# A change to a kernel

A Trainium2 kernel in Tile for eight cores. Each change is traced through the code before it is run; then its result is given, and at the end why.

## The inputs

From the reference program:

~~~python
kernel_name = 'mk_conv_preact_d1_conv_nchw512_98533f'
_drawn_inputs = setup_float32
def setup_float32(seed: int = 0):
    np.random.seed(seed)
    _w = jnp.asarray
    def _rec_inputs():
        import jax
        import jax.numpy as jnp
        _gk = jax.random.key(0)
        x = -0.000125 + 0.9999 * jax.random.normal(jax.random.fold_in(_gk, 1), (16, 512, 64, 64), jnp.float32)
        return x
    x = _rec_inputs()
    def _L0_conv_setup():
        import jax, jax.numpy as jnp
        import numpy as np
        B, C, H, W = (16, 512, 64, 64)
        D = C // 8
        key = jax.random.key(0)
        ks = jax.random.split(key, 8)
        s = 0.02
        x = jax.random.normal(ks[0], (B, C, H, W), dtype=jnp.float32)
        Wq = jax.random.normal(ks[1], (D, C), dtype=jnp.float32) * s
        bq = jnp.zeros((D,), dtype=jnp.float32)
        Wk = jax.random.normal(ks[2], (D, C), dtype=jnp.float32) * s
        bk = jnp.zeros((D,), dtype=jnp.float32)
        Wv = jax.random.normal(ks[3], (C, C), dtype=jnp.float32) * s
        bv = jnp.zeros((C,), dtype=jnp.float32)
        gamma = jnp.full((1,), 0.5, dtype=jnp.float32)
        return {'x': x, 'Wq': Wq, 'bq': bq, 'Wk': Wk, 'bk': bk, 'Wv': Wv, 'bv': bv, 'gamma': gamma}
    _L0_conv_all = _L0_conv_setup()
    _L0_conv_in = {k: v for k, v in _L0_conv_all.items() if k in ('Wq', 'bq', 'Wk', 'bk', 'Wv', 'bv', 'gamma', )}
    del _L0_conv_all
    return {
        "x": x,
        "L0_conv_Wq": _L0_conv_in["Wq"],
        "L0_conv_bq": _L0_conv_in["bq"],
        "L0_conv_Wk": _L0_conv_in["Wk"],
        "L0_conv_bk": _L0_conv_in["bk"],
        "L0_conv_Wv": _L0_conv_in["Wv"],
        "L0_conv_bv": _L0_conv_in["bv"],
        "L0_conv_gamma": _L0_conv_in["gamma"],
    }
def setup_float32(seed=0):
    import zlib
    import numpy as np
    out = dict(_drawn_inputs(seed))
    spreads = {'L0_conv_bq': (0.0, 0.1), 'L0_conv_bk': (0.0, 0.1), 'L0_conv_bv': (0.0, 0.1)}
    factors = {}
    for name, (base, spread) in spreads.items():
        noise = np.random.default_rng([zlib.crc32(name.encode()), seed]).standard_normal(out[name].shape)
        drawn = base * np.exp(spread * noise) if base else spread * noise
        out[name] = jnp.asarray(drawn.astype(out[name].dtype))
    for name, factor in factors.items():
        out[name] = (out[name] * factor).astype(out[name].dtype)
    return out
def setup_inputs():
    return {k: jnp.asarray(v).astype(jnp.bfloat16) for k, v in setup_float32(0).items()}
~~~

## The kernel

This version passes the check below.

~~~python
import numpy as np
from concourse import bass, mybir
from concourse.libnrt import logical_to_physical_core_id
from concourse.replica_groups import PhysicalAddress
from concourse.kernels.custom_comms.operand import get_peer_info
ET = mybir.EngineType
ALU = mybir.AluOpType
AF = mybir.ActivationFunctionType
AX = mybir.AxisListType
BF = mybir.dt.bfloat16
F32 = mybir.dt.float32
DEPTH = 3
AHEAD = 4
TW = 514
SGROUPS = [[0], [1], [2, 3], [4, 5], [6, 7, 8, 9], [10, 11, 12, 13, 14, 15]]
TGROUPS = [[0], [1], [2, 3], [4, 5], [6, 7], [8, 9], [10, 11], [12, 13], [14, 15]]
def input_shard_spec():
    return {"x": (None, None, ("core_a", "core_b", "hbm"), None)}
def peer(arm, r):
    tgt = logical_to_physical_core_id(
        arm.logical - arm.logical % 8 + r, arm.node_id_4, trn_type="TRN2"
    )
    return get_peer_info(arm.pa, PhysicalAddress.from_phys(tgt, node_id=arm.node_id_4))
def one_engine(mask):
    return mask & -mask
def kernel(tc, ins, outs):
    nc = tc.nc
    x, out = ins["x"], outs[0]
    xi = x[:].rearrange("b (q c) h w -> b c q (h w)", c=128)
    o = out[:].rearrange("b (q c) h w -> b c q (h w)", c=128)
    cgrp = np.arange(128)[:, None] // 16 == np.arange(8)[None, :]
    ident_d = nc.inline_tensor(np.eye(128, dtype=np.float32), name="ident_c")
    gi_d = nc.inline_tensor((cgrp / 128.0).astype(np.float32), name="gi_c")
    ge_d = nc.inline_tensor(np.ascontiguousarray(cgrp.T).astype(np.float32), name="ge_c")
    ind_d = nc.inline_tensor(np.tile(np.eye(8), (16, 1)).astype(np.float32), name="ind_c")
    with (
        tc.sbuf_pool(name="const", bufs=1) as const,
        tc.sbuf_pool(name="xp", bufs=1) as xp,
        tc.sbuf_pool(name="ringp", bufs=1) as ringp,
        tc.sbuf_pool(name="vtp", bufs=1) as vtp,
        tc.sbuf_pool(name="stp", bufs=1) as stp,
        tc.sbuf_pool(name="small", bufs=2) as small,
        tc.sbuf_pool(name="xhp", bufs=3) as xhp,
        tc.sbuf_pool(name="qp", bufs=6) as qp,
        tc.sbuf_pool(name="xtp", bufs=2) as xtp,
        tc.sbuf_pool(name="msg", bufs=1) as msg,
        tc.psum_pool(name="ptp", bufs=2) as ptp,
        tc.psum_pool(name="pk", bufs=1) as pk,
        tc.psum_pool(name="pt", bufs=1) as pt,
        tc.psum_pool(name="psm", bufs=1) as psm,
        tc.psum_pool(name="pmm", bufs=3) as pmm,
        tc.manual_schedule(),
    ):
        xs = [xp.tile([128, 4, 512], BF, name=f"x{b}") for b in range(16)]
        ring = [[ringp.tile([128, 4, 512], BF, name=f"ring{d}_{r}") for r in range(1, 8)] for d in range(DEPTH)]
        vts = [vtp.tile([128, len(g), TW], BF, name=f"vt{i}") for i, g in enumerate(TGROUPS)]
        evs = [stp.tile([8, 8, len(g) * 8], F32, name=f"ev{i}") for i, g in enumerate(SGROUPS)]
        ap1 = stp.tile([128, 16, 4], F32, name="ap1")
        ab = stp.tile([128, 16, 4, 2], F32, name="ab")
        wqT = const.tile([128, 4, 128], BF, name="wqT")
        wkT = const.tile([128, 4, 64], BF, name="wkT")
        wvT = const.tile([128, 4, 512], BF, name="wvT")
        wqk = xhp.tile([128, 4, 512], BF, name="xh")[:, 0, :]
        bq = const.tile([128, 1], F32, name="bq")
        bkb = const.tile([128, 64], F32, name="bkb")
        bv = const.tile([1, 512], BF, name="bv")
        gam = const.tile([128, 1], F32, name="gam")
        ident = const.tile([128, 128], BF, name="ident")
        gi = const.tile([128, 8], F32, name="gi")
        ge = const.tile([8, 128], F32, name="ge")
        ind = const.tile([128, 8], BF, name="ind")
        ones = const.tile([128, 1], BF, name="ones")
        wv = xhp.tile([128, 4, 512], BF, name="xh")
        def load(*bs):
            for b in bs:
                nc.sync.keepalive_nop([nc.sync.lower_ap(xs[b - 2][:])])
                nc.sync.dma_start(out=xs[b][:], in_=xi[b])
        def gate(ap):
            nc.sync.clobber_nop([nc.sync.lower_ap(ap)])
        for q in range(4):
            nc.sync.dma_start(out=xs[0][:, q, :], in_=xi[0][:, q, :])
        nc.sync.dma_start(out=xs[1][:], in_=xi[1])
        nc.gpsimd.dma_start(ident[:], ident_d[:])
        nc.gpsimd.dma_start(ind[:], ind_d[:])
        nc.scalar.dma_start(out=gi[:], in_=gi_d[:])
        nc.scalar.dma_start(out=ge[:], in_=ge_d[:])
        nc.scalar.dma_start(out=wqk[0:64, :], in_=ins["L0_conv_Wq"][:, :])
        nc.scalar.dma_start(out=wqk[64:128, :], in_=ins["L0_conv_Wk"][:, :])
        nc.gpsimd.dma_start(bkb[:], ins["L0_conv_bk"][:].rearrange("(u d) -> u d", u=1).broadcast_to([128, 64]))
        nc.vector.memset(bq[:], 0.0)
        nc.vector.memset(wqT[:], 0.0)
        nc.vector.memset(ones[:], 1.0)
        nc.gpsimd.dma_start(bq[0:64, :], ins["L0_conv_bq"][:].rearrange("(d u) -> d u", u=1))
        nc.gpsimd.dma_start(gam[:], ins["L0_conv_gamma"][:].rearrange("(d u) -> d u", u=1).broadcast_to([128, 1]))
        nc.gpsimd.dma_start(bv[:], ins["L0_conv_bv"][:].rearrange("(u c) -> u c", u=1))
        shared = [t[:] for d in ring for t in d] + [t[:] for t in vts] + [t[:] for t in evs]
        nsem = 7 * DEPTH + 3 + len(SGROUPS) + 2 * len(TGROUPS) + 48
        with tc.collective(replica_groups=[list(range(8))], sems=nsem, shared_outs=shared) as cc:
            sems = list(cc.sems)
            arrive = [[sems.pop() for r in range(7)] for d in range(DEPTH)]
            credit = [sems.pop() for _ in range(3)]
            ssem = [sems.pop() for _ in SGROUPS]
            tsem = [sems.pop() for _ in TGROUPS]
            vsem = [sems.pop() for _ in TGROUPS]
            ysent = [[sems.pop() for _ in range(2)] for _ in range(16)]
            csent = [sems.pop() for _ in range(16)]
            xh, qt, tmsg = {}, {}, {}
            def weights():
                pw = ptp.tile([128, 2, 512], BF, name="tp")
                for cb in range(4):
                    nc.tensor.transpose(pw[:, 0, cb * 128:(cb + 1) * 128], wqk[:, cb * 128:(cb + 1) * 128], ident[:])
                pv = pw[:, 0, :].rearrange("p (a b) -> p a b", a=4)
                nc.scalar.copy(wkT[:], pv[:, :, 64:128])
                nc.scalar.copy(wqT[:, :, 0:64], pv[:, :, 0:64])
            def weights_v():
                for cp in range(2):
                    pw = ptp.tile([128, 2, 512], BF, name="tp")
                    for u in range(2):
                        cb = cp * 2 + u
                        for ob in range(4):
                            nc.tensor.transpose(pw[:, u, ob * 128:(ob + 1) * 128], wv[:, ob, cb * 128:(cb + 1) * 128], ident[:])
                    nc.scalar.copy(wvT[:, cp * 2:cp * 2 + 2, :], pw[:])
            gof = {b: (i, g.index(b)) for i, g in enumerate(SGROUPS) for b in g}
            mvs = {}
            def st(b):
                i, k = gof[b]
                if k == 0:
                    mvs[i] = msg.tile([128, 6, 4, 2], F32, name="mv")
                mv = mvs[i]
                bst = small.tile([128, 4, 6], F32, name="bst")
                for cb in range(4):
                    nc.vector.bn_stats(bst[:, cb, :], xs[b][:, cb, :])
                for cb in range(4):
                    nc.vector.bn_aggr(mv[:, k, cb, :], bst[:, cb, :])
            def s_send(i):
                n = len(SGROUPS[i])
                mv = mvs[i][:, 0:n]
                sq = msg.tile([128, 6, 4], F32, name="sq")[:, 0:n]
                nc.vector.tensor_tensor(sq[:], mv[:, :, :, 0], mv[:, :, :, 0], ALU.mult)
                nc.vector.tensor_tensor(mv[:, :, :, 1], mv[:, :, :, 1], sq[:], ALU.add)
                ps = psm.tile([128, 512], F32, name="sm")
                nc.tensor.matmul(ps[0:8, 0:8 * n], gi[:], mv.rearrange("p a b c -> p (a b c)"), start=True, stop=True)
                sm = msg.tile([8, 48], F32, name="sm")[:, 0:8 * n]
                nc.vector.tensor_copy(sm[:], ps[0:8, 0:8 * n])
                inc = cc.remote_dma_broadcast_einops(evs[i][:], sm[:], remote_sem=ssem[i], repeat="R p f -> S p R f")
                cc.wait_inc(ssem[i], inc, acquire=[evs[i][:]])
            def stage_a(i):
                g = SGROUPS[i]
                n = len(g)
                red = msg.tile([8, 48], F32, name="red")[:, 0:8 * n]
                nc.vector.tensor_reduce(red[:], evs[i][:].rearrange("p r f -> p f r"), AX.X, ALU.add)
                ps = psm.tile([128, 512], F32, name="sm")
                nc.tensor.matmul(ps[:, 0:8 * n], ge[:], red[:], start=True, stop=True)
                st = msg.tile([128, 6, 4, 2], F32, name="st")[:, 0:n]
                nc.vector.tensor_copy(st[:].rearrange("p a b c -> p (a b c)"), ps[:, 0:8 * n])
                av = ab[:, g[0]:g[0] + n]
                var = msg.tile([128, 6, 4], F32, name="var")[:, 0:n]
                nc.vector.tensor_tensor(var[:], st[:, :, :, 0], st[:, :, :, 0], ALU.mult)
                nc.vector.tensor_tensor(var[:], st[:, :, :, 1], var[:], ALU.subtract)
                nc.vector.tensor_scalar(var[:], var[:], 0.0, 1e-5, ALU.max, ALU.add)
                nc.scalar.activation(var[:], var[:], AF.Sqrt)
                nc.vector.reciprocal(av[:, :, :, 0], var[:])
                nc.vector.scalar_tensor_tensor(av[:, :, :, 1], st[:, :, :, 0], -1.0, av[:, :, :, 0], ALU.mult, ALU.mult)
                nc.vector.tensor_scalar(ap1[:, g[0]:g[0] + n], av[:, :, :, 0], 1.0, None, ALU.add)
            tof = {b: (i, g.index(b)) for i, g in enumerate(TGROUPS) for b in g}
            kps, kts, xTs = {}, {}, {}
            def xh_(b):
                h = xh[b] = xhp.tile([128, 4, 512], BF, name="xh")
                for cb in range(4):
                    nc.vector.tensor_scalar(h[:, cb, :], xs[b][:, cb, :], ab[:, b, cb, 0:1], ab[:, b, cb, 1:2], ALU.mult, ALU.add)
            def kt_(b):
                h = xh[b]
                kp = kps[b] = pk.tile([128, 4 * 64 + 1], F32, name="kp")
                for j in range(4):
                    for cb in range(4):
                        nc.tensor.matmul(kp[:, j * 64:(j + 1) * 64], h[:, cb, j * 128:(j + 1) * 128], wkT[:, cb, :], start=cb == 0, stop=cb == 3)
                kt = kts[b] = xtp.tile([128, 4, 64], BF, name="kt")
                nc.vector.tensor_tensor(
                    kt[:], kp[:, 0:256].rearrange("p (a b) -> p a b", a=4),
                    bkb[:].rearrange("p (u d) -> p u d", u=1).broadcast_to([128, 4, 64]), ALU.add)
            def tr_(b):
                h = xh[b]
                xTs[b] = []
                for p in range(2):
                    xps = ptp.tile([128, 2, 512], BF, name="tp")
                    for u in range(2):
                        j = p * 2 + u
                        for cb in range(4):
                            nc.tensor.transpose(xps[:, u, cb * 128:(cb + 1) * 128], h[:, cb, j * 128:(j + 1) * 128], ident[:])
                    t = xtp.tile([128, 2, 512], BF, name="xT")
                    nc.scalar.copy(t[:], xps[:])
                    xTs[b].append(t)
            tms = {}
            def tt_(b):
                i, k = tof[b]
                if k == 0:
                    tms[i] = small.tile([64, 2, TW], BF, name="tm")
                tm, kp, kt, xT = tms[i], kps[b], kts[b], xTs[b]
                tp = pt.tile([64, 512], F32, name="tp")
                for j in range(4):
                    nc.tensor.matmul(kp[0:64, 256:257], kt[:, j, :], ones[:], start=j == 0, stop=j == 3)
                for j in range(4):
                    nc.tensor.matmul(tp[:], kt[:, j, :], xT[j // 2][:, j % 2, :], start=j == 0, stop=j == 3)
                nc.scalar.copy(tm[:, k, 512:514], kp[0:64, 256:257].broadcast_to([64, 2]))
                nc.scalar.copy(tm[:, k, 0:512], tp[:])
            def t_send(i):
                n = len(TGROUPS[i])
                inc = cc.remote_dma_broadcast_einops(
                    vts[i][64:128].rearrange("p a b -> p (a b)"), tms[i][:, 0:n, :].rearrange("p a b -> p (a b)"),
                    remote_sem=tsem[i], rearrange="R (S p) f -> S (R p) f")
                cc.wait_inc(tsem[i], inc, acquire=[vts[i][64:128].rearrange("p a b -> p (a b)")])
            def uq_(b):
                ps = pmm.tile([128, 512], F32, name="mm")
                for cb in range(4):
                    nc.tensor.matmul(ps[:], wqT[:, cb, :], xh[b][:, cb, :], start=cb == 0, stop=cb == 3)
                qt[b] = qp.tile([128, 512], BF, name="qt")
                nc.scalar.activation(qt[b][:], ps[:], AF.Identity, bias=bq[:, 0:1])
                for cb in range(4):
                    nc.scalar.activation(xs[b][:, cb, :], xs[b][:, cb, :], AF.Identity, bias=ab[:, b, cb, 1:2], scale=ap1[:, b, cb:cb + 1])
            def stage_v(i):
                g = TGROUPS[i]
                n = len(g)
                vt = vts[i]
                ps = psm.tile([128, 512], F32, name="sm")
                for k in range(n):
                    for cb in range(4):
                        c0 = k * 32 + cb * 8
                        nc.tensor.matmul(ps[:, c0:c0 + 8], vt[64:128, k, cb * 128:(cb + 1) * 128], ind[64:128, :], start=True, stop=True)
                    nc.tensor.matmul(ps[0:1, 256 + k * 8:264 + k * 8], vt[64:128, k, 512:513], ind[64:128, :], start=True, stop=True)
                to = small.tile([128, 2, 4, 8], BF, name="to")
                ks = small.tile([1, 16], BF, name="ks")
                nc.vector.tensor_copy(to[:, 0:n].rearrange("p a b c -> p (a b c)"), ps[:, 0:n * 32])
                nc.vector.tensor_copy(ks[:, 0:n * 8], ps[0:1, 256:256 + n * 8])
                vm = msg.tile([8, 2, TW], BF, name="vm")
                nc.vector.memset(vm[:, :, 512:514], 0.0)
                for k in range(n):
                    vp = pmm.tile([128, 512], F32, name="mm")
                    for cb in range(4):
                        nc.tensor.matmul(vp[0:8, :], to[:, k, cb, :], wvT[:, cb, :], start=cb == 0, stop=False)
                    nc.tensor.matmul(vp[0:8, :], ks[:, k * 8:(k + 1) * 8], bv[:], start=False, stop=True)
                    nc.scalar.activation(vm[:, k, 0:512], vp[0:8, :], AF.Copy, scale=gam[0:8, 0:1])
                inc = cc.remote_dma_broadcast_einops(
                    vt[0:64].rearrange("p a b -> p (a b)"), vm[:, 0:n, :].rearrange("p a b -> p (a b)"),
                    remote_sem=vsem[i], repeat="R p f -> S (R p) f")
                cc.wait_inc(vsem[i], inc, acquire=[vt[0:64].rearrange("p a b -> p (a b)")])
                return vm
            def stage_y(i):
                for k, b in enumerate(TGROUPS[i]):
                    for cb in range(4):
                        ps = pmm.tile([128, 512], F32, name="mm")
                        nc.tensor.matmul(ps[:], vts[i][:, k, cb * 128:(cb + 1) * 128], qt[b][:], start=True, stop=True)
                        nc.vector.tensor_tensor(xs[b][:, cb, :], xs[b][:, cb, :], ps[:], ALU.add)
            stored_of = {}
            def send(b):
                slots = ring[b % DEPTH]
                sem = arrive[b % DEPTH]
                for arm in tc.SwitchCoreId([ET.Pool, ET.SP], n=256):
                    rank = arm.logical % 8
                    if rank:
                        p = peer(arm, 0)
                        mask = p.peer_dma_mask
                        done = ysent[b][mask.bit_count() // 16]
                        if b >= DEPTH:
                            cc.wait_inc(credit[b % 3], 1, block_collective=True)
                        cc.remote_dma(
                            slots[rank - 1][:], xs[b][:], remote_sem=sem[rank - 1], local_sem=done,
                            pid=p.peer_pid, routing_id=p.peer_routing_id, dma_engine_mask=mask,
                        )
                        cc.wait_inc(done, mask.bit_count(), acquire_for_writing=[xs[b][:]])
                        continue
                    cc.wait_entry_barrier(synchronizes=[])
                    stored = stored_of.setdefault(arm.logical, [])
                    for r in range(8):
                        src = slots[r - 1] if r else xs[b]
                        if r:
                            cc.wait_inc(sem[r - 1], peer(arm, r).peer_dma_mask.bit_count(), acquire=[src[:]])
                        if len(stored) >= AHEAD:
                            gate(stored[-AHEAD][:])
                        nc.sync.dma_start(out=o[b][:, :, r * 512:(r + 1) * 512], in_=src[:])
                        stored.append(src)
                    old = b - DEPTH + 1
                    if old >= 0 and old + DEPTH < 16:
                        for r in range(1, 8):
                            p = peer(arm, r)
                            cc.remote_sem_update(
                                credit[(old + DEPTH) % 3], pid=p.peer_pid, routing_id=p.peer_routing_id,
                                dma_engine_mask=one_engine(p.peer_dma_mask), release=[ring[old % DEPTH][r - 1][:]],
                                local_sem=csent[b],
                            )
                        cc.wait_inc(csent[b], 7, acquire_for_writing=[ones[:]])
            def sends(i):
                for b in TGROUPS[i]:
                    send(b)
            def t_all(i):
                for b in TGROUPS[i]:
                    xh_(b)
                for b in TGROUPS[i]:
                    kt_(b)
                    tr_(b)
                    tt_(b)
                t_send(i)
            st(0)
            s_send(0)
            nc.sync.keepalive_nop([nc.sync.lower_ap(evs[0][:])])
            nc.sync.dma_start(out=wv[:], in_=ins["L0_conv_Wv"][:, :].rearrange("(q o) c -> o q c", o=128))
            load(*range(2, 10))
            weights()
            st(1)
            s_send(1)
            stage_a(0)
            t_all(0)
            stage_a(1)
            xh_(1)
            uq_(0)
            kt_(1)
            tr_(1)
            st(2)
            weights_v()
            stage_v(0)
            tt_(1)
            t_send(1)
            st(3)
            s_send(2)
            stage_y(0)
            sends(0)
            load(10, 11)
            uq_(1)
            stage_v(1)
            stage_a(2)
            t_all(2)
            stage_y(1)
            sends(1)
            load(12, 13, 14, 15)
            uq_(2)
            uq_(3)
            st(4)
            st(5)
            s_send(3)
            last = len(TGROUPS) - 1
            for i in range(2, last + 1):
                stage_v(i)
                if i in (2, 3, 5):
                    stage_a({2: 3, 3: 4, 5: 5}[i])
                if i < last:
                    t_all(i + 1)
                    for b in TGROUPS[i + 1]:
                        uq_(b)
                stage_y(i)
                sends(i)
                for b in {2: (6, 7, 8, 9), 3: (10, 11, 12), 4: (13, 14, 15)}.get(i, ()):
                    st(b)
                if i in (2, 4):
                    s_send({2: 4, 4: 5}[i])
~~~

## The check

Each version is built for the chip and then run in the instruction-level simulator with its race detector on. The run must end, and the outputs must be finite and agree with the reference within bounds. A version can fail by a data race, a semaphore race, a deadlock, NaN or inf, wrong values, a read of memory that it has not written, or a refusal by the build. The simulator fills memory that was never written with NaN and refuses most reads of bytes that still belong to an earlier tile. Tile gives a tile its slot at its first write; tiles of one tag take their slots in the order in which the code first writes them, while other ready work may be reordered; a deadlock over slots is found when the kernel is built.

## Change 1, to the kernel above

~~~diff
--- before.py
+++ after.py
@@ -32,6 +32,11 @@
     ident_d = nc.inline_tensor(np.eye(128, dtype=np.float32), name="ident_c")
     gi_d = nc.inline_tensor((cgrp / 128.0).astype(np.float32), name="gi_c")
     ge_d = nc.inline_tensor(np.ascontiguousarray(cgrp.T).astype(np.float32), name="ge_c")
+    sel_np = np.zeros((64, 2, 8, 2, 8), dtype=np.float32)
+    for d in range(64):
+        for k in range(2):
+            sel_np[d, k, d // 8, k, d % 8] = 1.0
+    sel_d = nc.inline_tensor(sel_np.reshape(64, 2, 128), name="sel_c")
     ind_d = nc.inline_tensor(np.tile(np.eye(8), (16, 1)).astype(np.float32), name="ind_c")
     with (
         tc.sbuf_pool(name="const", bufs=1) as const,
@@ -41,8 +46,9 @@
         tc.sbuf_pool(name="stp", bufs=1) as stp,
         tc.sbuf_pool(name="small", bufs=2) as small,
         tc.sbuf_pool(name="xhp", bufs=3) as xhp,
-        tc.sbuf_pool(name="qp", bufs=6) as qp,
-        tc.sbuf_pool(name="xtp", bufs=2) as xtp,
+        tc.sbuf_pool(name="qp", bufs=3) as qp,
+        tc.sbuf_pool(name="ktp", bufs=2) as ktp,
+        tc.sbuf_pool(name="xtp", bufs=4) as xtp,
         tc.sbuf_pool(name="msg", bufs=1) as msg,
         tc.psum_pool(name="ptp", bufs=2) as ptp,
         tc.psum_pool(name="pk", bufs=1) as pk,
@@ -53,15 +59,16 @@
     ):
         xs = [xp.tile([128, 4, 512], BF, name=f"x{b}") for b in range(16)]
         ring = [[ringp.tile([128, 4, 512], BF, name=f"ring{d}_{r}") for r in range(1, 8)] for d in range(DEPTH)]
-        vts = [vtp.tile([128, len(g), TW], BF, name=f"vt{i}") for i, g in enumerate(TGROUPS)]
+        vks = [vtp.tile([128, 512], BF, name=f"vt{i}") for i in range(len(TGROUPS))]
+        trs = [vtp.tile([64, 2, TW], BF, name=f"tr{i}") for i in range(3)]
         evs = [stp.tile([8, 8, len(g) * 8], F32, name=f"ev{i}") for i, g in enumerate(SGROUPS)]
         ap1 = stp.tile([128, 16, 4], F32, name="ap1")
         ab = stp.tile([128, 16, 4, 2], F32, name="ab")
-        wqT = const.tile([128, 4, 128], BF, name="wqT")
+        wqT = const.tile([128, 2, 4, 128], BF, name="wqT")
         wkT = const.tile([128, 4, 64], BF, name="wkT")
         wvT = const.tile([128, 4, 512], BF, name="wvT")
         wqk = xhp.tile([128, 4, 512], BF, name="xh")[:, 0, :]
-        bq = const.tile([128, 1], F32, name="bq")
+        bq = const.tile([128, 2], F32, name="bq")
         bkb = const.tile([128, 64], F32, name="bkb")
         bv = const.tile([1, 512], BF, name="bv")
         gam = const.tile([128, 1], F32, name="gam")
@@ -87,13 +94,16 @@
         nc.scalar.dma_start(out=wqk[0:64, :], in_=ins["L0_conv_Wq"][:, :])
         nc.scalar.dma_start(out=wqk[64:128, :], in_=ins["L0_conv_Wk"][:, :])
         nc.gpsimd.dma_start(bkb[:], ins["L0_conv_bk"][:].rearrange("(u d) -> u d", u=1).broadcast_to([128, 64]))
-        nc.vector.memset(bq[:], 0.0)
         nc.vector.memset(wqT[:], 0.0)
         nc.vector.memset(ones[:], 1.0)
-        nc.gpsimd.dma_start(bq[0:64, :], ins["L0_conv_bq"][:].rearrange("(d u) -> d u", u=1))
+        bqs = const.tile([64, 1], F32, name="bqs")
+        bqh = const.tile([64, 2], BF, name="bqh")
+        sel = const.tile([64, 2, 128], BF, name="sel")
+        nc.gpsimd.dma_start(sel[:], sel_d[:])
+        nc.gpsimd.dma_start(bqs[:], ins["L0_conv_bq"][:].rearrange("(d u) -> d u", u=1))
         nc.gpsimd.dma_start(gam[:], ins["L0_conv_gamma"][:].rearrange("(d u) -> d u", u=1).broadcast_to([128, 1]))
         nc.gpsimd.dma_start(bv[:], ins["L0_conv_bv"][:].rearrange("(u c) -> u c", u=1))
-        shared = [t[:] for d in ring for t in d] + [t[:] for t in vts] + [t[:] for t in evs]
+        shared = [t[:] for d in ring for t in d] + [t[:] for t in vks] + [t[:] for t in trs] + [t[:] for t in evs]
         nsem = 7 * DEPTH + 3 + len(SGROUPS) + 2 * len(TGROUPS) + 48
         with tc.collective(replica_groups=[list(range(8))], sems=nsem, shared_outs=shared) as cc:
             sems = list(cc.sems)
@@ -111,7 +121,18 @@
                     nc.tensor.transpose(pw[:, 0, cb * 128:(cb + 1) * 128], wqk[:, cb * 128:(cb + 1) * 128], ident[:])
                 pv = pw[:, 0, :].rearrange("p (a b) -> p a b", a=4)
                 nc.scalar.copy(wkT[:], pv[:, :, 64:128])
-                nc.scalar.copy(wqT[:, :, 0:64], pv[:, :, 0:64])
+                for k in range(2):
+                    for cb in range(4):
+                        nc.vector.tensor_copy(
+                            wqT[:, k, cb].rearrange("p (r k e) -> p r k e", r=8, k=2)[:, :, k, :],
+                            pv[:, cb, 0:64].rearrange("p (r e) -> p r e", r=8))
+                nc.vector.tensor_copy(bqh[:, 0:1], bqs[:])
+                nc.vector.tensor_tensor(bqh[:, 1:2], bqs[:], bqh[:, 0:1], ALU.subtract)
+                pb = psm.tile([128, 512], F32, name="sm")
+                for k in range(2):
+                    for u in range(2):
+                        nc.tensor.matmul(pb[:, k:k + 1], sel[:, k, :], bqh[:, u:u + 1], start=u == 0, stop=u == 1)
+                nc.vector.tensor_copy(bq[:], pb[:, 0:2])
             def weights_v():
                 for cp in range(2):
                     pw = ptp.tile([128, 2, 512], BF, name="tp")
@@ -170,13 +191,16 @@
                     nc.vector.tensor_scalar(h[:, cb, :], xs[b][:, cb, :], ab[:, b, cb, 0:1], ab[:, b, cb, 1:2], ALU.mult, ALU.add)
             def kt_(b):
                 h = xh[b]
-                kp = kps[b] = pk.tile([128, 4 * 64 + 1], F32, name="kp")
+                i, k = tof[b]
+                if k == 0:
+                    kps[i] = pk.tile([128, 2, 256], F32, name="kp")
+                kp = kps[i][:, k, :]
                 for j in range(4):
                     for cb in range(4):
                         nc.tensor.matmul(kp[:, j * 64:(j + 1) * 64], h[:, cb, j * 128:(j + 1) * 128], wkT[:, cb, :], start=cb == 0, stop=cb == 3)
-                kt = kts[b] = xtp.tile([128, 4, 64], BF, name="kt")
+                kt = kts[b] = ktp.tile([128, 4, 64], BF, name="kt")
                 nc.vector.tensor_tensor(
-                    kt[:], kp[:, 0:256].rearrange("p (a b) -> p a b", a=4),
+                    kt[:], kp.rearrange("p (a b) -> p a b", a=4),
                     bkb[:].rearrange("p (u d) -> p u d", u=1).broadcast_to([128, 4, 64]), ALU.add)
             def tr_(b):
                 h = xh[b]
@@ -195,61 +219,64 @@
                 i, k = tof[b]
                 if k == 0:
                     tms[i] = small.tile([64, 2, TW], BF, name="tm")
-                tm, kp, kt, xT = tms[i], kps[b], kts[b], xTs[b]
+                tm, kt, xT = tms[i], kts[b], xTs[b]
                 tp = pt.tile([64, 512], F32, name="tp")
+                kp = psm.tile([128, 512], F32, name="sm")
                 for j in range(4):
-                    nc.tensor.matmul(kp[0:64, 256:257], kt[:, j, :], ones[:], start=j == 0, stop=j == 3)
+                    nc.tensor.matmul(kp[0:64, 0:1], kt[:, j, :], ones[:], start=j == 0, stop=j == 3)
                 for j in range(4):
                     nc.tensor.matmul(tp[:], kt[:, j, :], xT[j // 2][:, j % 2, :], start=j == 0, stop=j == 3)
-                nc.scalar.copy(tm[:, k, 512:514], kp[0:64, 256:257].broadcast_to([64, 2]))
+                nc.scalar.copy(tm[:, k, 512:514], kp[0:64, 0:1].broadcast_to([64, 2]))
                 nc.scalar.copy(tm[:, k, 0:512], tp[:])
             def t_send(i):
                 n = len(TGROUPS[i])
                 inc = cc.remote_dma_broadcast_einops(
-                    vts[i][64:128].rearrange("p a b -> p (a b)"), tms[i][:, 0:n, :].rearrange("p a b -> p (a b)"),
+                    trs[i % 3][:, 0:n, :].rearrange("p a b -> p (a b)"), tms[i][:, 0:n, :].rearrange("p a b -> p (a b)"),
                     remote_sem=tsem[i], rearrange="R (S p) f -> S (R p) f")
-                cc.wait_inc(tsem[i], inc, acquire=[vts[i][64:128].rearrange("p a b -> p (a b)")])
-            def uq_(b):
+                cc.wait_inc(tsem[i], inc, acquire=[trs[i % 3][:, 0:n, :].rearrange("p a b -> p (a b)")])
+            def q_(b):
+                k = tof[b][1]
                 ps = pmm.tile([128, 512], F32, name="mm")
                 for cb in range(4):
-                    nc.tensor.matmul(ps[:], wqT[:, cb, :], xh[b][:, cb, :], start=cb == 0, stop=cb == 3)
+                    nc.tensor.matmul(ps[:], wqT[:, k, cb, :], xh[b][:, cb, :], start=cb == 0, stop=cb == 3)
                 qt[b] = qp.tile([128, 512], BF, name="qt")
-                nc.scalar.activation(qt[b][:], ps[:], AF.Identity, bias=bq[:, 0:1])
+                nc.scalar.activation(qt[b][:], ps[:], AF.Identity, bias=bq[:, k:k + 1])
+            def u_(b):
                 for cb in range(4):
                     nc.scalar.activation(xs[b][:, cb, :], xs[b][:, cb, :], AF.Identity, bias=ab[:, b, cb, 1:2], scale=ap1[:, b, cb:cb + 1])
-            def stage_v(i):
-                g = TGROUPS[i]
-                n = len(g)
-                vt = vts[i]
+            tos, kss = {}, {}
+            def v1_(i):
+                n = len(TGROUPS[i])
+                tr = trs[i % 3]
                 ps = psm.tile([128, 512], F32, name="sm")
                 for k in range(n):
                     for cb in range(4):
-                        c0 = k * 32 + cb * 8
-                        nc.tensor.matmul(ps[:, c0:c0 + 8], vt[64:128, k, cb * 128:(cb + 1) * 128], ind[64:128, :], start=True, stop=True)
-                    nc.tensor.matmul(ps[0:1, 256 + k * 8:264 + k * 8], vt[64:128, k, 512:513], ind[64:128, :], start=True, stop=True)
-                to = small.tile([128, 2, 4, 8], BF, name="to")
-                ks = small.tile([1, 16], BF, name="ks")
-                nc.vector.tensor_copy(to[:, 0:n].rearrange("p a b c -> p (a b c)"), ps[:, 0:n * 32])
+                        c0 = cb * 16 + k * 8
+                        nc.tensor.matmul(ps[:, c0:c0 + 8], tr[:, k, cb * 128:(cb + 1) * 128], ind[0:64, :], start=True, stop=True)
+                    nc.tensor.matmul(ps[0:1, 256 + k * 8:264 + k * 8], tr[:, k, 512:513], ind[0:64, :], start=True, stop=True)
+                to = tos[i] = small.tile([128, 4, 2, 8], BF, name="to")
+                ks = kss[i] = small.tile([1, 16], BF, name="ks")
+                if n == 1:
+                    nc.vector.memset(to[:], 0.0)
+                    nc.vector.memset(ks[:], 0.0)
+                nc.vector.tensor_copy(to[:, :, 0:n, :], ps[:, 0:64].rearrange("p (a b c) -> p a b c", a=4, b=2)[:, :, 0:n, :])
                 nc.vector.tensor_copy(ks[:, 0:n * 8], ps[0:1, 256:256 + n * 8])
-                vm = msg.tile([8, 2, TW], BF, name="vm")
-                nc.vector.memset(vm[:, :, 512:514], 0.0)
-                for k in range(n):
-                    vp = pmm.tile([128, 512], F32, name="mm")
-                    for cb in range(4):
-                        nc.tensor.matmul(vp[0:8, :], to[:, k, cb, :], wvT[:, cb, :], start=cb == 0, stop=False)
-                    nc.tensor.matmul(vp[0:8, :], ks[:, k * 8:(k + 1) * 8], bv[:], start=False, stop=True)
-                    nc.scalar.activation(vm[:, k, 0:512], vp[0:8, :], AF.Copy, scale=gam[0:8, 0:1])
-                inc = cc.remote_dma_broadcast_einops(
-                    vt[0:64].rearrange("p a b -> p (a b)"), vm[:, 0:n, :].rearrange("p a b -> p (a b)"),
-                    remote_sem=vsem[i], repeat="R p f -> S (R p) f")
-                cc.wait_inc(vsem[i], inc, acquire=[vt[0:64].rearrange("p a b -> p (a b)")])
-                return vm
-            def stage_y(i):
-                for k, b in enumerate(TGROUPS[i]):
-                    for cb in range(4):
-                        ps = pmm.tile([128, 512], F32, name="mm")
-                        nc.tensor.matmul(ps[:], vts[i][:, k, cb * 128:(cb + 1) * 128], qt[b][:], start=True, stop=True)
-                        nc.vector.tensor_tensor(xs[b][:, cb, :], xs[b][:, cb, :], ps[:], ALU.add)
+            def v2_(i):
+                to, ks = tos[i], kss[i]
+                vp = pmm.tile([128, 512], F32, name="mm")
+                for cb in range(4):
+                    nc.tensor.matmul(vp[0:16, :], to[:, cb].rearrange("p a b -> p (a b)"), wvT[:, cb, :], start=cb == 0, stop=False)
+                nc.tensor.matmul(vp[0:16, :], ks[:], bv[:], start=False, stop=True)
+                vm = msg.tile([16, 512], BF, name="vm")
+                nc.scalar.activation(vm[:], vp[0:16, :], AF.Copy, scale=gam[0:16, 0:1])
+                inc = cc.remote_dma_broadcast_einops(vks[i][:], vm[:], remote_sem=vsem[i], repeat="R p f -> S (R p) f")
+                cc.wait_inc(vsem[i], inc, acquire=[vks[i][:]])
+            def y_(b):
+                i = tof[b][0]
+                for cb in range(4):
+                    ps = pmm.tile([128, 512], F32, name="mm")
+                    nc.tensor.matmul(ps[:], vks[i][:, cb * 128:(cb + 1) * 128], qt[b][:], start=True, stop=True)
+                    nc.vector.tensor_tensor(xs[b][:, cb, :], xs[b][:, cb, :], ps[:], ALU.add)
             stored_of = {}
             def send(b):
                 slots = ring[b % DEPTH]
@@ -288,17 +315,6 @@
                                 local_sem=csent[b],
                             )
                         cc.wait_inc(csent[b], 7, acquire_for_writing=[ones[:]])
-            def sends(i):
-                for b in TGROUPS[i]:
-                    send(b)
-            def t_all(i):
-                for b in TGROUPS[i]:
-                    xh_(b)
-                for b in TGROUPS[i]:
-                    kt_(b)
-                    tr_(b)
-                    tt_(b)
-                t_send(i)
             st(0)
             s_send(0)
             nc.sync.keepalive_nop([nc.sync.lower_ap(evs[0][:])])
@@ -308,46 +324,81 @@
             st(1)
             s_send(1)
             stage_a(0)
-            t_all(0)
+            xh_(0)
+            kt_(0)
+            tr_(0)
+            tt_(0)
+            t_send(0)
+            st(2)
+            weights_v()
             stage_a(1)
             xh_(1)
-            uq_(0)
+            q_(0)
+            v1_(0)
+            v2_(0)
+            u_(0)
             kt_(1)
             tr_(1)
-            st(2)
-            weights_v()
-            stage_v(0)
             tt_(1)
             t_send(1)
             st(3)
+            y_(0)
+            send(0)
+            load(10, 11)
             s_send(2)
-            stage_y(0)
-            sends(0)
-            load(10, 11)
-            uq_(1)
-            stage_v(1)
+            q_(1)
+            v1_(1)
+            v2_(1)
+            u_(1)
             stage_a(2)
-            t_all(2)
-            stage_y(1)
-            sends(1)
+            xh_(2)
+            kt_(2)
+            tr_(2)
+            xh_(3)
+            y_(1)
+            send(1)
             load(12, 13, 14, 15)
-            uq_(2)
-            uq_(3)
+            kt_(3)
+            tr_(3)
+            tt_(2)
+            tt_(3)
+            t_send(2)
+            q_(2)
+            q_(3)
             st(4)
+            u_(2)
             st(5)
+            u_(3)
             s_send(3)
             last = len(TGROUPS) - 1
             for i in range(2, last + 1):
-                stage_v(i)
+                g = TGROUPS[i]
+                v1_(i)
+                v2_(i)
                 if i in (2, 3, 5):
                     stage_a({2: 3, 3: 4, 5: 5}[i])
                 if i < last:
-                    t_all(i + 1)
-                    for b in TGROUPS[i + 1]:
-                        uq_(b)
-                stage_y(i)
-                sends(i)
-                for b in {2: (6, 7, 8, 9), 3: (10, 11, 12), 4: (13, 14, 15)}.get(i, ()):
-                    st(b)
+                    n = TGROUPS[i + 1]
+                    for b in n:
+                        xh_(b)
+                    for b in n:
+                        kt_(b)
+                    for b in n:
+                        tr_(b)
+                    for b in n:
+                        tt_(b)
+                    t_send(i + 1)
+                more = {2: (6, 7, 8, 9), 3: (10, 11, 12), 4: (13, 14, 15)}.get(i, ())
+                h = len(more) // 2
+                for k, b in enumerate(g):
+                    y_(b)
+                    send(b)
+                    for m in (more[h:] if k else more[:h]):
+                        st(m)
+                if i < last:
+                    for b in n:
+                        q_(b)
+                    for b in n:
+                        u_(b)
                 if i in (2, 4):
                     s_send({2: 4, 4: 5}[i])
~~~

### Trace

1. Hunks in order.
   - `sel_np`/`sel_d`: new inline constant, [64, 2, 128].
   - Pools: `qp` goes from 6 to 3, `kt` moves to `ktp` (2), `xtp` goes from 2 to 4.
   - `vts` becomes nine `vks` [128, 512] plus three rotating `trs` [64, 2, 514], all in `shared`.
   - `wqT` gains a k axis and `bq` a second column; `bqs`, `bqh` and `sel` are new.
   - `weights`: DVE copies into `wqT`, and a matmul into tag `sm` builds `bq`.
   - `kt_`: `kp` is one [128, 2, 256] tile per group.
   - `tt_`: the key sum moves to tag `sm`; `t_send` targets `trs[i % 3]`.
   - `uq_`, `stage_v` and `stage_y` split into `q_`/`u_`, `v1_`/`v2_` and `y_`.
   - The schedule is rewritten.

2. Layout: do query rows meet the right value rows? `t_send` uses `"R (S p) f -> S (R p) f"`, so rank S gets features d = 8S..8S+7 from each R at partition 8R+p. `ind[0:64]` sums over R. `c0 = cb * 16 + k * 8` gives `to[:, cb, k, e]`, flattened to row 8k+e, and `ks` uses 8k+e too. `v2_` puts vm row 8k+e of rank R at vks partition 16R+8k+e. `wqT[:, k, cb]` viewed as `(r k e)` places d = 8r+e at 16r+8k+e, and `sel_np[d, k, d // 8, k, d % 8]` names the same place. The indices agree.

3. Does the other batch's half leak into y? The halves with the other k in `wqT` come from `memset(wqT[:], 0.0)`, and `bq` there is a sum of zero products. `y_` therefore multiplies those vks rows by 0, and they must be finite. For n = 1, `to` and `ks` are memset first, so vm rows 8..15 are 0. All 16 rows of vm are written and 8·16 = 128 partitions of vks arrive.

4. Bias: `bqh[:, 0:1]` is the bf16 rounding and column 1 the remainder. Two matmuls per k accumulate in fp32 (`start=u == 0, stop=u == 1`). The k = 1 start clears the bank's written-bits, but column 0 is already complete and its data stays. `bqs` and `sel` cast fp32/bf16 on gpsimd, the queue the Trainium skill's DMA page assigns to casts. Both are loaded before `weights`.

5. PSUM count: 2 + 1 + 1 + 1 + 3 = 8 banks. `kp` is 2·256·4 = 2048 bytes, one bank. In a pair, PE writes k = 1 while DVE may read k = 0 of that bank. Both accesses go through one tile, and bank-level dependencies serialize two engines there. Each j group finishes before the next start, so no open partial sum loses its bits.

6. Does single-slot `sm` deadlock? Each user (`weights`, `s_send`, `stage_a`, `tt_`, `v1_`) writes and evacuates it inside its own function. No later allocation precedes an earlier release in code order.

7. The `xh` slots (3): wqk, wv, xh0. xh1 needs wqk, read in `weights`. xh2 needs wv, and `weights_v` is earlier. xh3 needs xh0, and `q_(0)` is earlier. In the loop at i = 2, xh4 and xh5 need xh1 and xh2, whose `q_` calls are done. At i = 3, xh7 needs xh4, and `q_(4)` ended the previous trip. At the last prefetch (i = 7), xh14 and xh15 need xh11 and xh12, also done.

8. `qt` (3): q3 needs `y_(0)`, done. At the end of i = 2, q4 and q5 need y1 and y2, both done. At i = 3, q7 needs y4, done in that trip. `kt` (2): kt3 needs `tt_(1)`, and kt4 needs `tt_(2)`. `xT` (4): tr 2 and tr 3 fill four slots after tt 0 and tt 1. All are released earlier in code order.

9. The `trs` rotation has no credit. Can a peer's `t_send(3)` overwrite `trs[0]` before `v1_(0)` reads it? On receiver R, the `v1_(0)` matmuls feed `to`/`ks`, then `vp`, then vm, then the broadcast on `vsem[0]`. On sender S, `y_(0)` reads `vks[0]`, acquired by the full `vsem[0]` count from all ranks. PE then runs `tt_(4)` and `tt_(5)`, after `y_(0)` in program order, and the Trainium skill's tensor-engine page says matmuls start and complete in program order. Those feed `tms[3]`, which `t_send(3)` sends. So R's read precedes S's write even if `wait_inc` does not block the send queue.

10. Middle trip: `t_send(5)`, issued at i = 4, reuses `trs[2]`; `y_(2)` and `y_(3)` ran at i = 2. Last: `t_send(8)` at i = 7 reuses `trs[2]` of group 5, whose y ran at i = 5. The chain holds, and each group has its own `tsem` and `vsem`.

11. Statistics order: `st(10)` allocates `mvs[5]` after `s_send(4)`. The splits 6,7/8,9, then 10/11,12, then 13/14,15 cover every batch before its send. `stage_a` 3, 4 and 5 at i = 2, 3 and 5 precede xh4, xh6 and xh10. `u_(b)` follows `xh_(b)` and precedes `y_(b)` everywhere.

12. Credits: rank 0's `send(2)` frees ring 0 for the peers' `send(3)`. It needs only the peers' `send(2)` and earlier collectives. Interleaving y and send per batch adds no backward wait. `load(10, 11)` still follows `send(0)`.

13. SBUF bytes per partition:
    - xs 65536 + ring 86016 + vks 9216 + trs 6168 = 166936;
    - evs 4096, ap1/ab 768: 171800;
    - const 2048+512+4096+256+1024+256+32+512+512+38 = 9286: 181086;
    - small 4624, xh 12288, qp 3072, ktp 1024, xtp 8192: 210286;
    - msg 1984: 212270.
    
    Padding each tile to 32 bytes adds about 274, giving 212544 against 208 KiB = 212992. The old total, padded the same way, is near 212192. It fits by about 450 bytes.

14. Operands: `wqT` copies read bf16 PSUM on DVE, which may read any dtype. `tr` and `ind[0:64]` both start at partition 0. `vp[0:16]`, `gam[0:16]` and vm share 16 rows. No illegal operand appears.

15. Nothing traced reaches a failure. The riskiest new access is the remote write into the rotating `trs`, closed by `y_`'s acquired read of `vks` ahead of the later `tt_` on PE. The tight SBUF margin is the residual doubt. The forecast is a pass.

Verdict before the run: it passes the check (chance of passing: 77 in 100).

### Result

The version passed the check.

## Why change 1 passed

A near version was refused by the build:

~~~text
ValueError: Not enough space for pool "msg" with 1.9375 kb per partition, max_allocated=0 in MemoryType.SB. There was 1.21875 kb per partition left
Pool allocated at kernel.py:63
~~~

From that version to this one:

~~~diff
--- before.py
+++ after.py
@@ -47,5 +47,5 @@
         tc.sbuf_pool(name="small", bufs=2) as small,
         tc.sbuf_pool(name="xhp", bufs=3) as xhp,
-        tc.sbuf_pool(name="qp", bufs=4) as qp,
+        tc.sbuf_pool(name="qp", bufs=3) as qp,
         tc.sbuf_pool(name="ktp", bufs=2) as ktp,
         tc.sbuf_pool(name="xtp", bufs=4) as xtp,
~~~

The easiest place to break was SBUF space. This change adds `trs`, `sel`, a doubled `wqT` and two more `xtp` buffers, while `vks` and `vm` shrink. The near version differs only in `qp` having `bufs=4`. Its message says pool "msg" needed 1.9375 kb (1984 bytes) where 1.21875 kb (1248 bytes) were left, so it was 736 bytes short. One `qt` tile, [128, 512] bf16, takes 1024 bytes per partition. With `bufs=3`, 2272 bytes are left and `msg` fits with 288 to spare. The deciding rule, from the message, is that every pool must fit in what the earlier pools leave.

Three slots suffice because the new order frees them: `q_(3)` comes after `y_(0)`, and in the loop `q_(b)` for the next group runs after the `y_(b)` of the current one. At i = 2, `q_(4)` and `q_(5)` reuse slots read by `y_(1)` and `y_(2)`.

The three rotating `trs` tiles were the other risk. A sender's `t_send(3)` depends on `tt_(4)` and `tt_(5)`, queued on PE after `y_(0)`, which reads the acquired `vks[0]`. Those values exist only after each rank's `v1_(0)` read `trs[0]`. The Trainium skill's tensor-engine page says matmuls complete in program order.

The trace in hindsight. Steps 13 and 8 decided it: the pools fit and three `qt` slots are freed in time. Step 13 is false in "It fits by about 450 bytes". By the near version's message the margin is 2272 - 1984 = 288 bytes. The trace's own sum, 212544, is arithmetically right for the tiles it lists, and the 160-byte difference is not explained by the printed lines. The result settles step 15's doubt about space and step 9's question about the rotation, in the simulator; nothing on a chip was run.

To carry over. When a change moves SBUF between pools near the limit, total the pools in bytes and check that each cut `bufs` is covered by a last read placed before the reusing write in code order.
